# A change to a kernel

A Trainium2 kernel in raw Bass. Each change is traced through the code before it is run; then its result is given, and at the end why.

## The kernel

This version passes the check below. Parts that the changes do not touch are left out, as marked.

~~~python
import itertools
from contextlib import ExitStack
import concourse.bass as bass
from concourse import mybir
ALU = mybir.AluOpType
ACT = mybir.ActivationFunctionType
AXX = mybir.AxisListType.X
F32 = mybir.dt.float32
F32R = mybir.dt.float32r
BF16 = mybir.dt.bfloat16
I32 = mybir.dt.int32
U32 = mybir.dt.uint32
ds = bass.ds
P = 128
LN_EPS = 1e-5
CAPACITY_FACTOR = 1.25
TOP_K = 2
GN = 8
GROUPS = P // GN
# ... lines 20 to 24 left out
SG = GROUPS // STEPS
SC = SG * CPG
PAIR = 2
HALF = 64
BOTH = HALF + ROWS
# ... lines 30 to 35 left out
GCH = 35
GFIRST, GCYCLE = (5,), 4
RING = 9
# ... lines 39 to 43 left out
def gnn_ffn_kernel(nc, a, out, E):
    x, src, dst, pairs = a["x"], a["src"], a["dst"], a["pairs"]
    N, D = out.shape
    NX, _, F = a["W1"].shape
    T = -(-N // P)
    REST = N - (T - 1) * P
    KD, KF = D // P, F // P
# ... lines 51 to 68 left out
    GT = 3
    NG = (T - 1) // GT
    HELD, FIRST, SQUARED, FIX_FROM, EARLY = 24, 12, 22, 22, 16
    FIX_ENDS = [min(HELD, max(0, t + 1 - FIX_FROM)) for t in range(T)]
    ROOT_AT, KEY_AT = 13, 7
    SPLIT = HELD + 3
    HOT_AT, COUNT_AT = SPLIT + 1, SPLIT + 6
# ... lines 76 to 84 stand in the diff
    ND, NGATH, ITEMS = len(DENSE), len(GATHERED), GCH + 1
    NP = (ND + 1) // 2
    def even_runs(cols):
        at = 0
        while at < len(cols):
# ... lines 90 to 94 left out
    def picks(cols, every):
        for r in range(every):
            for at, n, col, step in even_runs(cols[r::every]):
                first = r + at * every
# ... lines 99 to 104 left out
    LAST = (ND - 1) % 2
    assert DENSE[ND - 3:] == [T - 3, T - 2, T - 1] and NGATH % len(GFIRST) == 0 and ROWS <= HALF
    def items(i, s):
        lo = FROM
# ... lines 109 to 116 left out
        m, lo, hi = items(i, s)
# ... lines 118 to 126 left out
    with ExitStack() as ctx:
        def sb(name, shape, dt=F32):
            return ctx.enter_context(nc.sbuf_tensor(name, shape, dt))
        def sem(name):
            return ctx.enter_context(nc.semaphore(name))
        x_parts = [(0, 4), (4, 12), (12, 24), (24, 36), (36, T)]
        ident = sb("ident", [P, P])
# ... lines 134 to 138 left out
        ones = sb("ones", [P, P])
# ... lines 140 to 175 left out
        scale = sb("scale", [P, T])
# ... lines 177 to 180 left out
        rstd = sb("rstd", [P, T])
        shift = sb("shift", [P, T])
# ... lines 183 to 189 left out
        route = sb("route", [1, 12, NX])
        route_ix = sb("route_ix", [1, 8], U32)
        zmean = sb("zmean", [P, KD])
# ... lines 193 to 205 stand in the diff
            def take(name, shape, dt=F32):
                size = 2 if dt == BF16 else WORD
                for n in shape[1:]:
                    size *= n
                t = nc.alloc_sbuf_tensor_at(name, shape, dt, offset=place_at[0])
                place_at[0] += -(-size // 64) * 64
# ... lines 212 to 222 stand in the diff
        total = room("total", [T, BOTH])
        cut = room("cut", [BOTH, NCUT, T])
# ... lines 225 to 228 left out
        block_key = room("block_key", [BOTH, NP])
        turned_x = room("turned_x", [P, 2, D])
# ... lines 231 to 245 stand in the diff
        fall = room("fall", [P, 1])
        iota_wide = room("iota_wide", [P, KEYS])
# ... lines 248 to 255 left out
        low_i = room("low_i", [P, COLS], I32)
        high_i = room("high_i", [P, COLS], I32)
# ... lines 258 to 264 stand in the diff
        hit = room("hit", [P, T, NRANGE])
        cand = room("cand", [P, T, NRANGE])
# ... lines 267 to 271 left out
        block_node = room("block_node", [P, T])
        table = room("table", [1, 3, T], I32)
# ... lines 274 to 289 stand in the diff
        b2w = room("b2w", [P, D])
        stf = room("stf", [P, GT, 6])
# ... lines 292 to 298 left out
        adj_ps, acc, zsum, rt_ps = banks[0:SG], banks[4:6], banks[6], banks[7]
# ... lines 300 to 304 left out
        zt_ps, h1_ps, y_ps = banks[0:2], banks[2:6], banks[6:8]
# ... lines 306 to 355 left out
        row_used = sem("row_used")
# ... lines 357 to 367 left out
        acc_ready = sem("acc_ready")
# ... lines 369 to 389 left out
        slot_free = sem("slot_free")
        zsum_ready = sem("zsum_ready")
# ... lines 392 to 398 stand in the diff
        x1b_first = sem("x1b_first")
        w2_in = [sem(f"w2_in{k}") for k in range(TOP_K)]
        w_split = sem("w_split")
        x1_in = [sem(f"x1_in{k}") for k in range(2)]
        shift_ready = sem("shift_ready")
        z_made = sem("z_made")
        prep = sem("prep")
        z_turned = sem("z_turned")
        zh_kept = sem("zh_kept")
        zl_kept = sem("zl_kept")
        h1_made = sem("h1_made")
        g_made = sem("g_made")
        gl_made = sem("gl_made")
# ... lines 412 to 419 left out
        N_WEIGHTS = 16 * 4
        N_LATE = 16 * 3
# ... lines 422 to 428 stand in the diff
        def hold(eng, semaphore, value):
            eng.wait_ge(semaphore, value)
            if not isinstance(value, int):
                eng.sem_inc(held, 1)
# ... lines 433 to 436 left out
        def sums_free(eng, d):
            eng.wait_ge(epi, d * EPI + (2 * EPI + 2))
# ... lines 439 to 446 left out
        def tab_made(eng):
            eng.wait_ge(lo_made, T - HELD)
            eng.wait_ge(lo_fixed, HELD)
        def is_dense(eng):
            eng.wait_ge(flag_ready, 1)
            return eng.value_load(flag[0:1, 0:1], min_val=0, max_val=EDGES + CPG * T * ROWS + T) == 0
        def by_runs(eng):
            eng.wait_ge(runs_flag_ready, 1)
            return eng.value_load(runs_flag[0:1, 0:1], min_val=0, max_val=EDGES + P * SEGS) == 0
        def block_edges(eng, d):
            return (eng.value_load(table[0:1, 0, ds(d, 1)], min_val=0, max_val=EDGES),
                    eng.value_load(table[0:1, 1, ds(d, 1)], min_val=1, max_val=MAXB),
# ... lines 459 to 470 stand in the diff
        def _(sp):
            sp.sem_inc(res_free, 2)
            sp.dma_start(dst_all[:, 0:COLS], dst[0:EDGES].rearrange("(p c) -> p c", p=P)).then_inc(edges_in, 16)
            with nc.allow_non_contiguous_dma(reason="the edge after each partition's last, once"):
# ... lines 475 to 486 left out
            def load_list(m):
                at = sp.value_load(list_starts[0:1, m:m + 1], min_val=0, max_val=2 * EDGES)
                sp.dma_start(lists[:, m % 2, :, :], pairs.rearrange("e s -> (e s)")[ds(at, 2 * P * GCH)].rearrange("(p c s) -> p c s", c=GCH, s=2)).then_inc(list_in[m % 2], 16)
            with sp.If(is_dense(sp)):
# ... lines 491 to 502 left out
                for d in range(T):
# ... lines 504 to 507 left out
                    if d in GATHERED[:NGATH - 2]:
                        m = GATHERED.index(d)
                        sp.wait_ge(row_used, (m + 1) * GCH)
                        load_list(m + 2)
                    if d == GATHERED[-1]:
                        sp.wait_ge(row_used, NGATH * GCH)
# ... lines 514 to 518 left out
            with sp.Else():
# ... lines 520 to 524 left out
                with sp.Fori(0, T) as d:
                    start, n, first = block_edges(sp, d)
                    with sp.Fori(0, n) as j:
                        b = first + j
                        at = nc.s_assert_within(start + j * BATCH, 0, EDGES, skip_runtime_bounds_check_because="a block's last batch starts before its last edge")
                        def edges(t, lo, hi):
                            return t[ds(at, BATCH)].rearrange("(p u) -> p u", u=U)[:, lo:hi]
                        for h, (lo, hi) in enumerate(PARTS):
                            sp.wait_ge(slot_free, b * U + hi)
                            sp.dma_start(src_ix[h][:, :], edges(src, lo, hi)).then_inc(src_in[h], 16)
# ... lines 535 to 543 stand in the diff
            def stored(kk, times):
                hold(sp, res_stored[kk], times * 16)
# ... lines 546 to 558 left out
        def _(pool):
            g = nc.gpsimd
            pool.sem_inc(x1_out, 2)
            pool.sem_inc(prep, 2 * PREP)
# ... lines 563 to 587 left out
            for i, node in enumerate(CUTS):
                cols = below[:, i, :].rearrange("p (j g) -> p j g", g=GROUPS)
                g.affine_select(out=cols, in_=cols, compare_op=ALU.is_gt, fill=0.0, base=node,
                                pattern=[[0, 2 * HALF // GROUPS], [GN, GROUPS]], channel_multiplier=-1).then_inc(consts, 1)
            def load_tile(d, k):
                g.dma_start(xin[:, k, :], x[ds(d * P, P), :]).then_inc(tile_in[k], 16)
# ... lines 594 to 596 left out
            def store_x1(d, k):
                hold(pool, epi, d * EPI + (2 * EPI + 5))
                g.dma_start(x1_dram[ds(d * P, P), :], x1[:, k, :]).then_inc(x1_stored[k], 16)
# ... lines 600 to 605 stand in the diff
            with pool.If(is_dense(pool)):
# ... lines 607 to 615 left out
                def gather(n):
# ... lines 617 to 621 left out
                    if n >= RING:
                        pool.wait_ge(row_used, n - RING + 1)
# ... lines 624 to 627 left out
                def ends(i):
# ... lines 629 to 635 left out
                    if i == FROM - 2:
                        for n in range(RING):
                            gather(n)
                pool.wait_ge(starts_ready, N_STARTS)
                for q in range(3):
# ... lines 641 to 651 stand in the diff
                    g.iota(buf[:, :], pattern, base=0, channel_multiplier=m, allow_small_or_imprecise_dtypes=True).then_inc(g_consts, 1)
                pool.wait_ge(table_ready, 1)
                pool.wait_ge(h_stored, 16)
                def gathers(d):
                    load_tile(d, 0)
                    _, n, first = block_edges(pool, d)
# ... lines 658 to 669 left out
                with pool.Fori(0, T) as d:
# ... lines 671 to 686 stand in the diff
            def powers(gr):
# ... lines 688 to 699 left out
        def _(dve):
# ... lines 701 to 711 left out
            dve.sem_inc(zl_kept, KD)
# ... lines 713 to 768 left out
            with dve.If(by_runs(dve)):
                for c in range(RSTEPS):
                    k, cols = c % 2, slice(c * SC, (c + 1) * SC)
# ... lines 772 to 932 left out
            with dve.If(is_dense(dve)):
# ... lines 934 to 1007 left out
                between = {}
# ... lines 1009 to 1029 left out
            with dve.Else():
# ... lines 1031 to 1079 left out
                def gathered_block(d, nodes):
                    _, n, first = block_edges(dve, d)
                    with dve.Fori(0, n) as j:
# ... lines 1083 to 1085 left out
                        v.tensor_scalar(dst_loc[:, :], dst_ix[:, :], block_node[:, ds(d, 1)], None, ALU.subtract).then_inc(loc_ready, 1)
# ... lines 1087 to 1100 left out
            rs = [0]
            def rstep(ins):
                rs[0] += 1
                ins.then_inc(rt, 1)
            def rsettled():
                dve.wait_ge(rt, rs[0])
            def row(i, n=NX):
# ... lines 1108 to 1113 stand in the diff
            rstep(v.scalar_tensor_tensor(out=row(0), in0=rt_ps[0:1, 0:NX], scalar=-1.0, in1=br[:, :], op0=ALU.mult, op1=ALU.subtract))
# ... lines 1115 to 1120 stand in the diff
            rstep(v.tensor_scalar(row(2), row(10), cell(2), float(N), ALU.mult, ALU.mult))
            rstep(v.tensor_scalar(row(1), row(10), cell(2), None, ALU.mult))
            rsettled()
            rstep(v.reciprocal(row(3), row(2)))
            rsettled()
            rstep(v.tensor_scalar(row(4), row(3), CAP, 1.0, ALU.mult, ALU.min))
            rsettled()
            rstep(v.scalar_tensor_tensor(out=row(5), in0=row(1), scalar=-1.0, in1=row(4), op0=ALU.mult, op1=ALU.mult))
            rsettled()
            rstep(v.tensor_reduce(cell(3), row(5), AXX, ALU.min))
            assert rs[0] == ROUTE_EXP[1]
            dve.wait_ge(rt_act, 2)
            rstep(v.max(row(7), row(6)))
# ... lines 1134 to 1159 stand in the diff
                    v.tensor_tensor(gl[:, k, c, 0:n], gf[:, c % GF, 0:n], gh[:, k, c, 0:n].bitcast(F32), ALU.subtract).then_inc(gl_made, 1)
            def bc(row, n):
                return row[:, :].rearrange("p (o d) -> p o d", o=1).to_broadcast([P, n, D])
            def prepare(g, k, n):
                dve.wait_ge(done, g * (2 * GT) + 2 * GT)
                dve.wait_ge(z_made, g * GT + n)
                v.tensor_tensor(zb[:, k, 0:n, :], zf[:, k, 0:n, :], bc(b2w, n), ALU.add).then_inc(prep, 1)
                v.tensor_tensor(x1b[:, k, 0:n, :], x1f[:, k, 0:n, :], bc(beta_bc, n), ALU.add).then_inc(prep, 1)
            def out_stats(g, k, m):
# ... lines 1169 to 1171 left out
                dve.wait_ge(prep, g * PREP + (2 * PREP + 1))
                dve.wait_ge(done, t * 2 + (2 * GT + 2))
                y = y_ps[(k * GT + m) % 2]
                v.tensor_tensor(pre[:, m, :], y[:, 0:D], zb[:, k, m, :], ALU.add).then_inc(norm, 1)
# ... lines 1176 to 1182 left out
                v.tensor_scalar(vare[:, ds(t, 1)], mvf[:, m, 1:2], LN_EPS, None, ALU.add).then_inc(norm, 1)
            def out_end(g, k, m):
                t = g * GT + m
                v.scalar_tensor_tensor(out=pre[:, m, :], in0=pre[:, m, :], scalar=mvf[:, m, 0:1], in1=gamma_bc[:, :],
                                       op0=ALU.subtract, op1=ALU.mult).then_inc(done, 1)
                dve.wait_ge(pow_ready, t + 1)
                dve.wait_ge(done, t * 2 + (4 * GT + 1))
                dve.wait_ge(prep, g * PREP + (2 * PREP + 2))
# ... lines 1191 to 1193 left out
            def output(g, k, n, between=None):
                out_stats(g, k, 0)
                if between:
                    between()
                for m in range(1, n):
# ... lines 1199 to 1214 stand in the diff
            rsettled()
            rstep(v.scalar_tensor_tensor(out=b2w[:, :], in0=b2e[:, 1, :], scalar=wts[:, 1:2], in1=b2w[:, :],
                                         op0=ALU.mult, op1=ALU.add))
# ... lines 1218 to 1224 stand in the diff
            assert rs[0] == ROUTE_END
            dve.wait_ge(z_made, GT)
            v.tensor_tensor(zb[:, 0, :, :], zf[:, 0, :, :], bc(b2w, GT), ALU.add).then_inc(prep, PREP)
# ... lines 1228 to 1240 left out
        def _(act):
            s = nc.scalar
            act.sem_inc(bank_kept, SG)
            act.sem_inc(zh_kept, KD)
# ... lines 1245 to 1248 left out
            s.activation(unused_rise[:, :], rise[:, :], ACT.Relu, scale=-1.0, accum_out=fall[:, :]).then_inc(fall_made, 1)
# ... lines 1250 to 1268 left out
            def tile_step(t, then=None):
# ... lines 1270 to 1276 left out
                if t == HELD - 2:
                    act.wait_ge(root_in, 2)
                    s.activation(sd1[:, FIRST:T], scale[:, FIRST:T], ACT.Sqrt).then_inc(root_made, 1)
                for i in range(FIX_ENDS[t - 1] if t else 0, FIX_ENDS[t]):
                    fix(i)
                if t == ROOT_AT:
                    act.wait_ge(deg_kept, 1)
                    s.activation(sd[:, :], deg_sb[:, :], ACT.Sqrt, bias=ones[:, 0:1]).then_inc(root_made, 1)
                    act.wait_ge(root_in, 1)
                    s.activation(sd1[:, 0:FIRST], scale[:, 0:FIRST], ACT.Sqrt).then_inc(root_made, 1)
                if t == KEY_AT:
                    act.wait_ge(iota_made, 3)
                    s.copy(iota_key[:, :, :], iota_wide[:, :].rearrange("p (n o) -> p n o", o=1).to_broadcast([P, KEYS, PAIR])).then_inc(key_made, 1)
# ... lines 1290 to 1293 left out
            def last_tiles(between):
                for t in range(SPLIT, T):
                    tile_step(t, between.get(t))
            def deviation(d):
# ... lines 1298 to 1303 stand in the diff
                    s.copy(turned[:, q % 2, :, :].rearrange("p v r -> p (v r)"), edge_ps).then_inc(turned_kept, 1)
                def keep_counts(b, k, s_):
                    for j in range(SG // 2):
                        act.wait_ge(bank_ready, b * (STEPS * SG) + (s_ * SG + 2 * j + 2 + 2 * SG))
                        at = (s_ * SG + 2 * j) * GN
                        s.copy(adj[k][:, :].rearrange("p (q n) -> p q n", n=P)[:, :, at:at + 2 * GN].rearrange("p q (b n) -> p q b n", b=2),
# ... lines 1310 to 1314 left out
                def hot_rows(i, s_):
                    made = chunks(i, s_) if i < ND else []
                    for n in made:
# ... lines 1318 to 1320 left out
                        if n >= RING:
                            act.wait_ge(row_used, n - RING + 1)
                        s.activation(hot_row[:, u, :], iota[:, :], ACT.Square, bias=own_dst[:, c:c + 1]).then_inc(squared, 1)
                    if made:
                        act.wait_ge(squared, made[-1] + 1)
                        first, n = made[0] % RING, len(made)
                        for lo, hi in ((first, min(first + n, RING)), (0, max(first + n - RING, 0))):
                            if hi > lo:
                                hot = hot_row[:, lo:hi, :].rearrange("p u n -> p (u n)")
                                s.activation(hot, hot.bitcast(F32), ACT.Relu, scale=-1.0, bias=ones[:, 0:1]).then_inc(hot_row_made, hi - lo)
# ... lines 1331 to 1345 left out
                keep_first(GROUPS - 1)
                for b in range(1, ND):
# ... lines 1348 to 1374 stand in the diff
                        act.wait_ge(y_made, g * GT + GT)
                    act.wait_ge(h1_made, g * CF + (c + 1))
                    bias = b1e[:, c // KF, c % KF:c % KF + 1]
# ... lines 1378 to 1395 stand in the diff
            gelus(0, 0, GT * P, range(2, CF))
            act.wait_ge(rt, ROUTE_WTS)
            for k in range(TOP_K):
                act.wait_ge(w2_in[k], 16)
                s.activation(W2h[:, k, :, :], W2e[:, k, :, :], ACT.Copy, scale=wts[:, k:k + 1]).then_inc(w_split, 1)
            half = CF // 2
# ... lines 1402 to 1413 left out
        def _(pe):
            mm = nc.tensor.matmul
# ... lines 1416 to 1419 left out
            pe.sem_inc(z_turned, 2)
# ... lines 1421 to 1423 left out
            for q in range(KD):
                last = mm(cum_ps[:, 0:D], ones[:, :], W[:, q, 1:D + 1], start=(q == 0), stop=(q == KD - 1))
            last.then_inc(w_mean, 1)
            def turn_x(t):
# ... lines 1428 to 1432 left out
                for q in range(KD):
                    last = nc.tensor.transpose(turn_ps[t % 2][:, q * P:(q + 1) * P], xs[:, t, q * P:(q + 1) * P], ident[:, :])
                last.then_inc(x_turned, 1)
            def make_h(t):
# ... lines 1437 to 1441 left out
                for q in range(KD):
                    last = mm(h_ps[t % 2][:, 0:D + 1], xT[t % 4][:, q * P:(q + 1) * P], W[:, q, :], start=(q == 0), stop=(q == KD - 1))
# ... lines 1444 to 1458 left out
            with pe.If(by_runs(pe)):
                for c in range(RSTEPS):
                    k = c % 2
                    pe.wait_ge(ones_ready, c * 2 + 2)
                    for q in range(SC):
                        last = mm(deg[:, 0:T], hot_src[:, k, :, q], hot_run[k][:, q // PAIR, :, q % PAIR],
# ... lines 1465 to 1469 left out
            with pe.Else():
                pe.wait_ge(consts, N_CONSTS)
                mm(deg[:, 0:T], zero[:, :], zero[:, 0:T], start=True, stop=True)
                def count(c, k):
                    pe.wait_ge(ones_ready, c * 2 + 2)
                    for q in range(SC):
                        last = mm(deg[:, 0:T], hot_src[:, k, :, q], hot_blk[k][:, :, q], start=False, stop=True, skip_group_check=True)
# ... lines 1477 to 1486 left out
            mm(cum_ps[0:T, 0:BOTH], deg_sb[:, :], ones[:, 0:BOTH], start=True, stop=True).then_inc(cum_made, 1)
# ... lines 1488 to 1490 left out
            for i in range(NCUT):
                last = mm(off_ps[0:BOTH, i * T:(i + 1) * T], below[:, i, 0:BOTH], deg_sb[:, :], start=False, stop=True, skip_group_check=True)
            last.then_inc(off_made, 1)
# ... lines 1494 to 1497 left out
            mm(flag_ps[0:1, 0:1], lost[0:ROWS, :], ones[0:ROWS, 0:1], start=False, stop=True).then_inc(flag_made, 1)
            tiles(at + 4, SPLIT)
            pe.wait_ge(weights_in, N_WEIGHTS)
            def logits():
                pe.wait_ge(rt, 1)
                for q in range(KD):
                    last = mm(rt_ps[0:1, 0:NX], zmean[:, q:q + 1], Wr[:, q, :], start=(q == 0), stop=(q == KD - 1))
                last.then_inc(rt_pe, 1)
            def zacc_sums():
                mm(zsum[:, 0:KD], ones[:, :], shift_sum[:, :].to_broadcast([P, KD]), start=True, stop=True, skip_group_check=True)
                for q in range(KD):
                    mm(zsum[:, q:q + 1], zacc[:, q * P:(q + 1) * P], ones[:, 0:1], start=False, stop=True, skip_group_check=True)
            def last_shift():
                pe.wait_ge(shift_ready, 3)
                mm(zsum[:, 0:KD], ones[0:REST, :], shift[0:REST, T - 1:T].to_broadcast([REST, KD]), start=False, stop=True, skip_group_check=True).then_inc(zsum_ready, 1)
# ... lines 1513 to 1518 stand in the diff
                    pe.wait_ge(decoded, q * 4 + 5)
                    if q:
                        pe.wait_ge(turned_kept, q)
                    for i, row in enumerate((place_row, key_row)):
                        last = mm(edge_ps[:, i * BOTH:(i + 1) * BOTH], row[:, :], order[:, :], start=True, stop=True)
                    last.then_inc(edges_turned, 1)
                def count_edges(b, s):
                    kk = s % 2
                    pe.wait_ge(hot_ready, b * ((1 + CPG) * STEPS) + (1 + CPG) * (s + 1))
                    for g in range(SG):
                        pe.wait_ge(bank_kept, b * (STEPS * SG) + (s * SG + g + 1))
                        for j, (lo, hi) in enumerate(WIN):
                            last = mm(adj_ps[g][:, lo:hi], hot_src[:, kk, :, j * SG + g], hot_win[kk][j][:, g // PAIR, :, g % PAIR],
                                      start=(j == 0), stop=True, skip_group_check=True)
                        last.then_inc(bank_ready, 1)
                def count_first(i):
# ... lines 1535 to 1538 left out
                    for j, (lo, hi) in enumerate(WIN):
                        last = mm(first_ps[i % 3][:, lo:hi], hot_src[:, s % 2, :, j * SG + g], hot_win[s % 2][j][:, g // PAIR, :, g % PAIR],
                                  start=(j == 0), stop=True, skip_group_check=True)
                    last.then_inc(bank_ready, 1)
                def add_rows(i, lo, hi):
                    k, d = i % 2, DENSE[i]
                    order_of = [q for q in range(T) if q != d] + [d]
                    for at in range(lo, hi):
# ... lines 1547 to 1549 left out
                        last = mm(acc[k][:, :], adj[k][:, q * P:(q + 1) * P], tab[:, q, :], start=(at == 0), stop=(at == T - 1), skip_group_check=True)
# ... lines 1551 to 1553 left out
                def add_gathered(i, s):
                    m, lo, hi = items(i, s)
                    for j in range(lo, hi):
# ... lines 1557 to 1561 left out
                        if j < GCH:
                            pe.wait_ge(hot_row_made, n + 1)
                            pe.wait_ge(row_in[n % RING], n // RING * 16 + 16)
                            mm(acc_row[:, :], hot_row[:, n % RING, :], row[:, n % RING, :], start=(j == 0), stop=False, skip_group_check=True).then_inc(row_used, 1)
                        else:
                            mm(acc_row[:, :], ident_r[:, :], tab[:, GATHERED[m], :], start=False, stop=True, skip_group_check=True).then_inc(acc_ready, 1)
# ... lines 1568 to 1587 left out
                        count_first(t - COUNT_AT)
                tab_made(pe)
# ... lines 1590 to 1595 stand in the diff
                zacc_sums()
                pe.wait_ge(epi, (T + 2) * EPI)
                for q in range(KD):
                    mm(zsum[:, q:q + 1], x1[0:REST, (T - 1) % 2, q * P:(q + 1) * P], rstd[0:REST, T - 1:T], start=False, stop=True, skip_group_check=True)
# ... lines 1600 to 1602 left out
            with pe.Else():
# ... lines 1604 to 1607 left out
                for k in range(2):
                    last = nc.tensor.transpose(lim_ps[k][0:T, 0:P], lim[:, k, :], ident[:, :])
                last.then_inc(lim_turned, 1)
                pe.wait_ge(g_pro, G_SPAN)
                for k, (col, mat) in enumerate(((0, ident[0:T, 0:T]), (3, ident[0:T, 0:T]), (3, before[:, 0, :]))):
                    last = mm(table_ps[k], span[:, col:col + 1], mat, start=True, stop=True)
                last.then_inc(table_made, 1)
                pe.wait_ge(table_ready, 1)
                with pe.Fori(0, T) as d:
                    _, n, first = block_edges(pe, d)
                    pe.wait_ge(epi, d * EPI + EPI + 2)
                    mm(acc[0][:, :], ident_r[:, :], tile(tab, d), start=True, stop=True)
                    with pe.Fori(0, n) as j:
                        b = first + j
                        for u in range(U):
                            pe.wait_ge(onehot_ready, b * U + (u + 1 + U))
                            pe.wait_ge(rows_in[u], (b + 1) * 16)
# ... lines 1625 to 1654 stand in the diff
            def output(g, k, n, between=None):
                pe.wait_ge(rt, ROUTE_END)
                pe.wait_ge(gl_made, g * CF + (CF + GF))
                for m in range(n):
                    if m == 1 and between:
# ... lines 1660 to 1662 left out
                    for c in range(CF):
                        mm(y[:, 0:2 * D], gh[:, k, c, m * P:(m + 1) * P], W2s[:, c // KF, c % KF, :, :].rearrange("p h d -> p (h d)"),
                           start=(c == 0), stop=False, skip_group_check=True)
                        last = mm(y[:, 0:D], gl[:, k, c, m * P:(m + 1) * P], W2h[:, c // KF, c % KF, :],
                                  start=False, stop=(c == CF - 1), skip_group_check=True)
# ... lines 1668 to 1679 stand in the diff
            output(1, 1, GT, lambda: turn_z(3, 1, GT))
            with pe.Fori(1, NG // 2 - 1) as i:
                for k in range(2):
                    hidden(i * 2 + (k + 1), 1 - k, GT * P)
                    output(i * 2 + k, k, GT, lambda: turn_z(i * 2 + (k + 2), k, GT))
# ... lines 1685 to 1718 left out
~~~

## The check

Each version is built for the chip and then run in the instruction-level simulator with its race detector on. The run must end, and the outputs must be finite and agree with the reference within bounds. A version can fail by a data race, a semaphore race, a deadlock, NaN or inf, wrong values, a read of memory that it has not written, or a refusal by the build. The simulator fills memory that was never written with NaN and refuses most reads of bytes that still belong to an earlier tile.

## Change 1, to the kernel above

~~~diff
--- before.py
+++ after.py
@@ -76,9 +76,10 @@
     assert COUNT_AT + GROUPS == T
     assert FIX_ENDS[-1] == HELD and FIX_ENDS[HELD - 1] < FIRST
     ROOT = float(D) ** 0.5
-    WARM = (12, 12, 2)
+    WARM = (9, 8, 4)
     CF = TOP_K * KF
     GF = 4
+    EARLY_W1 = 2
     GATHERED = sorted(d for first in GFIRST for d in range(first, T - 3, GCYCLE))
     FROM = 2
     DENSE = [d for d in range(T) if d not in GATHERED]
@@ -193,13 +194,14 @@
         wts = sb("wts", [P, TOP_K])
         b1e = sb("b1e", [P, TOP_K, KF])
         WORD = 4
-        TAB_AT = nc.sbuf_usable_end - (T * 2 * D + 2 * P * T) * WORD
-        TAB_AT -= TAB_AT % 64
-        ADJ_AT = TAB_AT + T * 2 * D * WORD
-        REGION_END = ADJ_AT + 2 * P * T * WORD
-        RING_AT = TAB_AT - RING * (2 * D + P) * WORD - 2 * GCH * 2 * WORD - 64
+        ADJ_AT = nc.sbuf_usable_end - (T * 2 * D + 2 * P * T) * WORD
+        ADJ_AT -= ADJ_AT % 64
+        TAB_AT = ADJ_AT + 2 * P * T * WORD
+        REGION_END = TAB_AT + T * 2 * D * WORD
+        W1_AT = ADJ_AT - EARLY_W1 * KD * F * WORD
+        assert (NX - EARLY_W1) * KD * F <= P * T and LAST == 1
+        RING_AT = ADJ_AT - RING * (2 * D + P) * WORD - 2 * GCH * 2 * WORD - 64
         RING_AT -= RING_AT % 64
-        print("SB", nc.sbuf_base, RING_AT, TAB_AT)
         assert nc.sbuf_base <= RING_AT, (nc.sbuf_base, RING_AT)
         def tenants(at, end=REGION_END):
             place_at = [at]
@@ -212,11 +214,11 @@
                 assert place_at[0] <= end
                 return t
             return take
-        room = tenants(RING_AT, TAB_AT)
+        room = tenants(RING_AT, ADJ_AT)
         row = room("row", [P, RING, 2 * D], F32R)
         hot_row = room("hot_row", [P, RING, P], F32R)
         lists = room("lists", [P, 2, GCH, 2], I32)
-        room = tenants(RING_AT, TAB_AT)
+        room = tenants(RING_AT, ADJ_AT)
         W = room("W", [P, KD, D + 1])
         below = room("below", [P, NCUT, 2 * HALF])
         before = room("before", [T, NCUT, T])
@@ -231,15 +233,17 @@
         iota_blk = room("iota_blk", [P, T, PAIR], BF16)
         xstats = room("xstats", [P, T, 6])
         xmv = room("xmv", [P, T, 2])
-        room = tenants(RING_AT, TAB_AT)
+        W1a = tenants(W1_AT, TAB_AT)("W1a", [P, NX, KD, F])
+        room = tenants(RING_AT, W1_AT)
         gamma_bc, beta_bc = (room(n, [P, D]) for n in ("gamma_bc", "beta_bc"))
         b1_rows = room("b1_rows", [NX * KF, P])
+        x1f, zf = (room(n, [P, 2, GT, D]) for n in ("x1f", "zf"))
         tab = tenants(TAB_AT)("tab", [P, T, 2 * D], F32R)
         room = tenants(ADJ_AT)
         adj = [room(f"adj{k}", [P, P * T], F32R) for k in range(2)]
         xs = tenants(ADJ_AT)("xs", [P, T, D])
         y_tab = tenants(TAB_AT)("y_tab", [P, HELD, 2 * D])
-        room = tenants(TAB_AT + EARLY * 2 * D * WORD, ADJ_AT)
+        room = tenants(TAB_AT + EARLY * 2 * D * WORD)
         dst_all = room("dst_all", [P, COLS + 1], I32)
         rise = room("rise", [P, COLS])
         unused_rise = room("unused_rise", [P, COLS], BF16)
@@ -258,7 +262,7 @@
         low7 = room("low7", [P, COLS], BF16)
         high = room("high", [P, COLS], BF16)
         xT = [turned_x[:, 0, :], turned_x[:, 1, :], x1[:, 0, :], x1[:, 1, :]]
-        room = tenants(ADJ_AT)
+        room = tenants(ADJ_AT, TAB_AT)
         rows = room("rows", [P, U, 2 * D])
         onehot = room("onehot", [P, U, P])
         dst_gen = room("dst_gen", [P, COLS], I32)
@@ -274,16 +278,17 @@
         src_ix = [room(f"src_ix{h}", [P, hi - lo], I32) for h, (lo, hi) in enumerate(PARTS)]
         dst_ix = room("dst_ix", [P, U], I32)
         dst_loc = room("dst_loc", [P, U])
-        room = tenants(TAB_AT)
-        W1e = room("W1e", [P, TOP_K, KD, F])
+        room = tenants(ADJ_AT)
+        gl = room("gl", [P, 2, CF, GT * P], F32R)
+        assert 2 * CF * GT * P >= (NX - EARLY_W1) * KD * F
         W2e = room("W2e", [P, TOP_K, KF, D])
         W1h, W1l = (room(n, [P, TOP_K, KD, F], F32R) for n in ("W1h", "W1l"))
         W2s = room("W2s", [P, TOP_K, KF, 2, D], F32R)
         W2h, W2l = W2s[:, :, :, 0, :], W2s[:, :, :, 1, :]
         zTh, zTl = (room(n, [P, 2, KD, GT * P], F32R) for n in ("zTh", "zTl"))
-        gh, gl = (room(n, [P, 2, CF, GT * P], F32R) for n in ("gh", "gl"))
+        gh = room("gh", [P, 2, CF, GT * P], F32R)
         gf = room("gf", [P, GF, GT * P])
-        x1f, zf, zb, x1b = (room(n, [P, 2, GT, D]) for n in ("x1f", "zf", "zb", "x1b"))
+        zb, x1b = (room(n, [P, 2, GT, D]) for n in ("zb", "x1b"))
         pre = room("pre", [P, GT, D])
         res = room("res", [P, 2, D])
         b2e = room("b2e", [P, TOP_K, D])
@@ -392,7 +397,7 @@
         rt = sem("rt")
         rt_pe = sem("rt_pe")
         rt_act = sem("rt_act")
-        w1_in = [sem(f"w1_in{k}") for k in range(TOP_K)]
+        w1_in = sem("w1_in")
         b1_turned = sem("b1_turned")
         b1_ready = sem("b1_ready")
         b2_in = [sem(f"b2_in{k}") for k in range(TOP_K)]
@@ -422,7 +427,8 @@
         EPI = 8
         NORM = 5
         PREP = 2
-        ROUTE_IX, ROUTE_W, ROUTE_WTS, ROUTE_W1, ROUTE_B2, ROUTE_END = 12, 16, 17, 19, 21, 23
+        ROUTE_IX, ROUTE_W, ROUTE_W1, ROUTE_WTS, ROUTE_B2, ROUTE_END = 12, 18, 20, 21, 23, 25
+        LOW_W1 = (15, 19)
         ROUTE_EXP = (3, 10, 14)
         G_LIM, G_SPAN = 9, 15
         block = ctx.enter_context(nc.Block())
@@ -459,12 +465,14 @@
                     eng.value_load(table[0:1, 2, ds(d, 1)], min_val=0, max_val=MAXB * T))
         def x1_group(g, n):
             return x1_dram[ds(g * (GT * P), n * P), :].rearrange("(t p) d -> p t d", p=P)
-        def load_W1(eng, k):
+        def chosen(eng, k):
+            return eng.value_load(route_ix[0:1, k:k + 1], min_val=0, max_val=NX - 1)
+        HALF_F = [slice(h * F // 2, (h + 1) * F // 2) for h in range(2)]
+        def first_layer(e, cols):
+            return W1a[:, ds(e, 1), :, cols].rearrange("p o k f -> p (o k) f")
+        def load_W2(eng, k):
             eng.wait_ge(rt, ROUTE_IX)
-            e = eng.value_load(route_ix[0:1, k:k + 1], min_val=0, max_val=NX - 1)
-            eng.dma_start(W1e[:, k, :, :], a["W1"][ds(e, 1), :, :].rearrange("e (k p) f -> p (e k) f", p=P)).then_inc(w1_in[k], 16)
-            return e
-        def load_W2(eng, k, e):
+            e = chosen(eng, k)
             eng.dma_start(b2e[:, k, :], a["b2"][ds(e, 1), :].to_broadcast([P, D])).then_inc(b2_in[k], 16)
             eng.dma_start(W2e[:, k, :, :], a["W2"][ds(e, 1), :, :].rearrange("e (k p) d -> p (e k) d", p=P)).then_inc(w2_in[k], 16)
         @block.sync
@@ -535,9 +543,7 @@
                             if h == 0:
                                 sp.wait_ge(dst_free, b + 1)
                                 sp.dma_start(dst_ix[:, :], edges(dst, 0, U)).then_inc(dst_in, 16)
-            e = load_W1(sp, 0)
-            sp.wait_ge(w1_in[1], 16)
-            load_W2(sp, 0, e)
+            load_W2(sp, 0)
             def store(t, kk, n):
                 sp.wait_ge(done, t * 2 + (2 * GT * 2 + 2))
                 sp.dma_start(out[ds(t * P, n), :], res[0:n, kk, :]).then_inc(res_stored[kk], 16)
@@ -600,6 +606,9 @@
             def finish_x1(k, stored):
                 hold(pool, x1_stored[k], stored)
                 pool.sem_inc(x1_out, 1)
+            def load_W1(lo, hi):
+                for e in range(lo, hi):
+                    g.dma_start(W1a[:, e, :, :], a["W1"][e, :, :].rearrange("(k p) f -> p k f", p=P)).then_inc(w1_in, 16)
             def load_x1():
                 for k in range(2):
                     g.dma_start(x1f[:, k, :, :], x1_group(k, GT)).then_inc(x1_in[k], 16)
@@ -641,11 +650,14 @@
                     load_edges(q)
                 for i in range(ND):
                     ends(i)
-                pool.wait_ge(acc_ready, T)
+                pool.wait_ge(row_used, NGATH * GCH)
+                load_W1(0, EARLY_W1)
                 for d in (2 * GT - 2, 2 * GT - 1):
                     landed, value = x1_landed(d)
                     pool.wait_ge(landed, value)
                 load_x1()
+                pool.wait_ge(acc_ready, T - 1)
+                load_W1(EARLY_W1, NX)
             with pool.Else():
                 tab_made(pool)
                 for buf, pattern, m in ((gpos, [[RANGE, NRANGE]], COLS), (block_node, [[P, T]], 0), (batch_starts, [[BATCH, MAXB]], 0)):
@@ -671,16 +683,16 @@
                     gathers(d)
                 pool.wait_ge(acc_ready, T)
                 pool.wait_ge(x1_out, T + 2)
+                load_W1(0, NX)
                 load_x1()
             def power(t):
                 hold(pool, norm, t * NORM + 3 * NORM)
                 g.tensor_tensor(rstdf[:, ds(t, 1)], vare[:, ds(t, 1)], neg_half[:, :], ALU.pow).then_inc(pow_ready, 1)
-            e = load_W1(pool, 1)
+            load_W2(pool, 1)
             pool.wait_ge(x1_out, T + 2)
             pool.wait_ge(x1b_first, 1)
             hold(pool, z_made, GT)
             g.dma_start(x1f[:, 0, :, :], x1_group(2, GT)).then_inc(x1_in[0], 16)
-            load_W2(pool, 1, e)
             def load_next(gr, k, n):
                 hold(pool, prep, gr * PREP + 3 * PREP)
                 g.dma_start(x1f[:, k, 0:n, :], x1_group(gr + 2, n)).then_inc(x1_in[k], 16)
@@ -1108,6 +1120,17 @@
                 return route[0:1, i, 0:n]
             def cell(i):
                 return route[0:1, 8, i:i + 1]
+            def low_z(g, k, n, q):
+                dve.wait_ge(zh_kept, g * KD + (KD + q + 1))
+                v.tensor_tensor(zTl[:, k, q, 0:n], zt_ps[q][:, 0:n], zTh[:, k, q, 0:n].bitcast(F32), ALU.subtract).then_inc(zl_kept, 1)
+            def split_z(g, k, n):
+                for q in range(KD):
+                    low_z(g, k, n, q)
+            def low_W1(k, e):
+                for h, cols in enumerate(HALF_F):
+                    dve.wait_ge(w_split, 2 * k + h + 1)
+                    rstep(v.tensor_tensor(W1l[:, k, :, cols], first_layer(e, cols), W1h[:, k, :, cols].bitcast(F32), ALU.subtract))
+            low_z(0, 0, GT * P, 0)
             dve.wait_ge(zsum_ready, 1)
             rstep(v.tensor_scalar(zmean[:, :], zsum[:, 0:KD], 1.0 / N, None, ALU.mult))
             dve.wait_ge(rt_pe, 1)
@@ -1115,6 +1138,7 @@
             rsettled()
             rstep(v.tensor_reduce(cell(0), row(0), AXX, ALU.min))
             assert rs[0] == ROUTE_EXP[0]
+            low_z(0, 0, GT * P, 1)
             dve.wait_ge(rt_act, 1)
             rstep(v.reciprocal(cell(2), cell(1)))
             rsettled()
@@ -1134,26 +1158,25 @@
             rsettled()
             rstep(v.max_index(route_ix[:, :], row(7), row(6)))
             assert rs[0] == ROUTE_IX
+            rsettled()
+            e0 = chosen(dve, 0)
             rstep(v.reciprocal(cell(5), cell(4)))
             rsettled()
             rstep(v.tensor_scalar(row(9, TOP_K), row(7, TOP_K), cell(5), -1.0, ALU.mult, ALU.mult))
-            assert rs[0] == ROUTE_EXP[2]
+            assert rs[0] == ROUTE_EXP[2] and rs[0] + 1 == LOW_W1[0]
+            low_W1(0, e0)
+            e1 = chosen(dve, 1)
             dve.wait_ge(rt_act, 3)
             rstep(v.reciprocal(cell(7), cell(6)))
             rsettled()
             rstep(v.tensor_scalar(row(11, TOP_K), row(10, TOP_K), cell(7), None, ALU.mult))
             assert rs[0] == ROUTE_W
-            dve.wait_ge(rt_pe, 2)
-            rstep(v.tensor_copy(wts[:, :], rt_ps[:, 64:64 + TOP_K]))
-            rsettled()
             dve.wait_ge(b1_turned, 1)
-            for k in range(TOP_K):
-                e = dve.value_load(route_ix[0:1, k:k + 1], min_val=0, max_val=NX - 1)
+            for k, e in enumerate((e0, e1)):
                 v.tensor_copy(b1e[:, k, :], zsum[:, ds(e * KF + P, KF)]).then_inc(b1_ready, 1)
-            def split_z(g, k, n):
-                for q in range(KD):
-                    dve.wait_ge(zh_kept, g * KD + (KD + q + 1))
-                    v.tensor_tensor(zTl[:, k, q, 0:n], zt_ps[q][:, 0:n], zTh[:, k, q, 0:n].bitcast(F32), ALU.subtract).then_inc(zl_kept, 1)
+            assert rs[0] + 1 == LOW_W1[1]
+            low_W1(1, e1)
+            assert rs[0] == ROUTE_W1 and TOP_K == 2
             def split_g(g, k, n, tiles=range(CF)):
                 for c in tiles:
                     dve.wait_ge(g_made, g * (2 * CF) + (2 * c + 10))
@@ -1199,16 +1222,15 @@
                     out_stats(g, k, m)
                     out_end(g, k, m - 1)
                 out_end(g, k, n - 1)
-            split_z(0, 0, GT * P)
             dve.wait_ge(x1_in[0], 16)
             dve.wait_ge(late_in, N_LATE)
             v.tensor_tensor(x1b[:, 0, :, :], x1f[:, 0, :, :], bc(beta_bc, GT), ALU.add).then_inc(x1b_first, 1)
-            for k in range(TOP_K):
-                dve.wait_ge(w_split, k + 1)
-                rstep(v.tensor_tensor(W1l[:, k, :, :], W1e[:, k, :, :], W1h[:, k, :, :].bitcast(F32), ALU.subtract))
-            assert rs[0] == ROUTE_W1 and TOP_K == 2
             split_g(0, 0, GT * P, range(2))
             split_z(1, 1, GT * P)
+            dve.wait_ge(rt_pe, 2)
+            rstep(v.tensor_copy(wts[:, :], rt_ps[:, 64:64 + TOP_K]))
+            assert rs[0] == ROUTE_WTS
+            rsettled()
             for k in range(TOP_K):
                 dve.wait_ge(b2_in[k], 16)
             rstep(v.tensor_scalar(b2w[:, :], b2e[:, 0, :], wts[:, 0:1], None, ALU.mult))
@@ -1218,7 +1240,7 @@
             assert rs[0] == ROUTE_B2
             split_g(0, 0, GT * P, range(2, CF))
             for k in range(TOP_K):
-                dve.wait_ge(w_split, TOP_K + k + 1)
+                dve.wait_ge(w_split, 2 * TOP_K + k + 1)
                 rstep(v.scalar_tensor_tensor(out=W2l[:, k, :, :], in0=W2e[:, k, :, :], scalar=wts[:, k:k + 1],
                                              in1=W2h[:, k, :, :].bitcast(F32), op0=ALU.mult, op1=ALU.subtract))
             dve.wait_ge(x1b_first, 1)
@@ -1298,6 +1320,22 @@
                 act.wait_ge(epi, d * EPI + (2 * EPI + 7))
                 s.copy(mean[:, ds(d, 1)], mvb[:, 0:1]).then_inc(sd2_made, 1)
                 s.activation(sd[:, 0:1], mvb[:, 1:2], ACT.Sqrt, bias=eps[:, :]).then_inc(sd2_made, 1)
+            def normalise_again(g, k, n, loaded, first=0):
+                act.wait_ge(x1_in[k], loaded)
+                act.wait_ge(z_turned, g + 1)
+                act.wait_ge(prep, g * PREP + PREP)
+                for m in range(first, n):
+                    t = g * GT + m
+                    s.activation(zf[:, k, m, :], x1f[:, k, m, :], ACT.Identity, scale=rstd[:, ds(t, 1)], bias=shift[:, ds(t, 1)]).then_inc(z_made, 1)
+            def keep_z(g, k, n):
+                act.wait_ge(z_turned, g + 3)
+                for q in range(KD):
+                    s.copy(zTh[:, k, q, 0:n], zt_ps[q][:, 0:n]).then_inc(zh_kept, 1)
+            def first_groups():
+                act.wait_ge(shift_ready, 1)
+                normalise_again(0, 0, GT, 16)
+                normalise_again(1, 1, GT, 16)
+                keep_z(0, 0, GT * P)
             with act.If(is_dense(act)):
                 def keep_edges(q):
                     act.wait_ge(edges_turned, q + 2)
@@ -1348,27 +1386,18 @@
                     counts(b)
                 deviation(T - 3)
                 deviation(T - 2)
+                first_groups()
                 act.wait_ge(epi, (T - 1) * EPI + (2 * EPI + 7))
                 s.activation(sd[:, 0:1], mvb[:, 1:2], ACT.Sqrt, bias=eps[:, :]).then_inc(sd2_made, 1)
             with act.Else():
                 last_tiles({})
                 with act.Fori(0, T) as d:
                     deviation(d)
+                first_groups()
             def exponents(i, out, in_, n, least, total_at):
                 act.wait_ge(rt, ROUTE_EXP[i])
                 s.activation(route[0:1, out, 0:n], route[0:1, in_, 0:n], ACT.Exp, bias=least, scale=-1.0,
                              accum_out=route[0:1, 8, total_at:total_at + 1]).then_inc(rt_act, 1)
-            def normalise_again(g, k, n, loaded, first=0):
-                act.wait_ge(x1_in[k], loaded)
-                act.wait_ge(z_turned, g + 1)
-                act.wait_ge(prep, g * PREP + PREP)
-                for m in range(first, n):
-                    t = g * GT + m
-                    s.activation(zf[:, k, m, :], x1f[:, k, m, :], ACT.Identity, scale=rstd[:, ds(t, 1)], bias=shift[:, ds(t, 1)]).then_inc(z_made, 1)
-            def keep_z(g, k, n):
-                act.wait_ge(z_turned, g + 3)
-                for q in range(KD):
-                    s.copy(zTh[:, k, q, 0:n], zt_ps[q][:, 0:n]).then_inc(zh_kept, 1)
             def gelus(g, k, n, tiles):
                 for c in tiles:
                     if c == 0:
@@ -1378,18 +1407,17 @@
                     s.activation(gh[:, k, c, 0:n], h1_ps[c % 4][:, 0:n], ACT.Gelu, bias=bias).then_inc(g_made, 1)
                     act.wait_ge(gl_made, g * CF + (c + 1))
                     s.activation(gf[:, c % GF, 0:n], h1_ps[c % 4][:, 0:n], ACT.Gelu, bias=bias).then_inc(g_made, 1)
+            def high_W1(k, e):
+                for cols in HALF_F:
+                    s.copy(W1h[:, k, :, cols], first_layer(e, cols)).then_inc(w_split, 1)
             exponents(0, 10, 0, NX, route[0:1, 8, 0:1], 1)
-            act.wait_ge(shift_ready, 3)
-            normalise_again(0, 0, GT - 1, 16)
             exponents(1, 6, 5, NX, route[0:1, 8, 3:4], 4)
-            normalise_again(0, 0, GT, 16, GT - 1)
+            act.wait_ge(w1_in, NX * 16)
+            act.wait_ge(rt, ROUTE_IX)
+            high_W1(0, chosen(act, 0))
             exponents(2, 10, 9, TOP_K, route[0:1, 9, 0:1], 6)
             s.activation(sd1[:, 0:1], eps[:, :], ACT.Gelu)
-            keep_z(0, 0, GT * P)
-            normalise_again(1, 1, GT, 16)
-            for k in range(TOP_K):
-                act.wait_ge(w1_in[k], 16)
-                s.copy(W1h[:, k, :, :], W1e[:, k, :, :]).then_inc(w_split, 1)
+            high_W1(1, chosen(act, 1))
             act.wait_ge(b1_ready, TOP_K)
             gelus(0, 0, GT * P, range(2))
             keep_z(1, 1, GT * P)
@@ -1513,6 +1541,14 @@
             def stay_warm(n):
                 for _ in range(n):
                     mm(banks[2][:, :], hot_src[:, 0, :, 0], hot_key[:, 0, 0:512], start=True, stop=True)
+            def turn_z(g, k, n):
+                pe.wait_ge(z_made, g * GT + n)
+                pe.wait_ge(zh_kept, g * KD + KD)
+                pe.wait_ge(zl_kept, g * KD + KD)
+                for m in range(n):
+                    for q in range(KD):
+                        last = nc.tensor.transpose(zt_ps[q][:, m * P:(m + 1) * P], zf[:, k, m, q * P:(q + 1) * P], ident[:, :])
+                last.then_inc(z_turned, 1)
             pe.wait_ge(flag_ready, 1)
             with pe.If(is_dense(pe)):
                 def turn_edges(q):
@@ -1590,6 +1626,7 @@
                 pe.wait_ge(bank_kept, SG + GROUPS)
                 for i in range(ND):
                     window(i)
+                turn_z(0, 0, GT)
                 stay_warm(WARM[0])
                 pe.wait_ge(zsum_done, T + 1)
                 pe.wait_ge(shift_ready, 2)
@@ -1625,30 +1662,27 @@
                             mm(acc[0][:, :], onehot[:, u, :], rows[:, u, :], start=False, stop=True, skip_group_check=True).then_inc(slot_free, 1)
                     pe.wait_ge(slot_free, (first + n + 1) * U)
                     pe.sem_inc(acc_ready, 1)
+                turn_z(0, 0, GT)
                 pe.wait_ge(zsum_done, T + 2)
                 pe.wait_ge(shift_ready, 2)
                 zacc_sums()
                 last_shift()
                 logits()
-            def turn_z(g, k, n):
-                pe.wait_ge(z_made, g * GT + n)
-                pe.wait_ge(zh_kept, g * KD + KD)
-                pe.wait_ge(zl_kept, g * KD + KD)
-                for m in range(n):
-                    for q in range(KD):
-                        last = nc.tensor.transpose(zt_ps[q][:, m * P:(m + 1) * P], zf[:, k, m, q * P:(q + 1) * P], ident[:, :])
-                last.then_inc(z_turned, 1)
-            def hidden(g, k, n):
+            def hidden(g, k, n, between=None):
                 pe.wait_ge(zl_kept, g * KD + 2 * KD)
                 for e in range(TOP_K):
-                    pe.wait_ge(w_split, e + 1)
+                    if e and between:
+                        between()
                     for f in range(KF):
                         c = e * KF + f
+                        half, opens = f * 2 // KF, f % (KF // 2) == 0
+                        if opens:
+                            pe.wait_ge(w_split, 2 * e + half + 1)
                         pe.wait_ge(g_made, g * (2 * CF) + (2 * c + 2))
                         terms = [(W1h, z, q) for q in range(KD) for z in (zTh, zTl)] + [(W1l, zTh, q) for q in range(KD)]
                         for i, (w, z, q) in enumerate(terms):
-                            if f == 0 and i == 2 * KD:
-                                pe.wait_ge(rt, ROUTE_WTS + 1 + e)
+                            if opens and i == 2 * KD:
+                                pe.wait_ge(rt, LOW_W1[e] + half)
                             last = mm(h1_ps[c % 4][:, 0:n], w[:, e, q, f * P:(f + 1) * P], z[:, k, q, 0:n],
                                       start=(i == 0), stop=(i == len(terms) - 1))
                         last.then_inc(h1_made, 1)
@@ -1668,12 +1702,12 @@
                     last.then_inc(y_made, 1)
             pe.wait_ge(late_in, N_LATE)
             nc.tensor.transpose(zsum[:, P:P + NX * KF], b1_rows[:, :], ident[0:NX * KF, 0:NX * KF]).then_inc(b1_turned, 1)
-            turn_z(0, 0, GT)
-            pe.wait_ge(rt, ROUTE_W)
-            mm(rt_ps[:, 64:64 + TOP_K], ones[0:1, :], route[0:1, 11, 0:TOP_K], start=True, stop=True).then_inc(rt_pe, 1)
             turn_z(1, 1, GT)
             stay_warm(WARM[2])
-            hidden(0, 0, GT * P)
+            def share_weights():
+                pe.wait_ge(rt, ROUTE_W)
+                mm(rt_ps[:, 64:64 + TOP_K], ones[0:1, :], route[0:1, 11, 0:TOP_K], start=True, stop=True).then_inc(rt_pe, 1)
+            hidden(0, 0, GT * P, share_weights)
             hidden(1, 1, GT * P)
             output(0, 0, GT, lambda: turn_z(2, 0, GT))
             hidden(2, 0, GT * P)
~~~

### Trace

1. Inventory, in diff order.
- `WARM` becomes (9, 8, 4); `EARLY_W1 = 2` is new.
- The `adj` and `tab` regions swap places. `W1_AT` and `W1a` (all NX first layers) are new, and the ring room ends at `ADJ_AT`.
- `x1f`, `zf` move to the ring area. `gl` moves to `ADJ_AT`, and `W1e` goes.
- One `w1_in` replaces two. The `ROUTE_*` values are renumbered and `LOW_W1` is new.
- SP drops its W1 load. Pool loads all W1 early, and its `load_W2` moves up.
- DVE: `low_z`, `low_W1`, `e0`, `e1`; the `wts` copy comes later.
- ACT: `first_groups`, `high_W1`.
- PE: `turn_z(0, 0)` early, `hidden` waits in halves, `share_weights` inside `hidden`.

2. Shapes. `y[:, 0:2 * D]` in one bank and `zt_ps = banks[0:2]` fit D=256, KD=2. `COUNT_AT + GROUPS == T` gives 33+16, so T=49. GT=3, NG=16. `v.max` over `row(6)` suggests NX=8. F is not printed; F=512 makes KF=4, CF=8. With those, `(NX - 2)*KD*F` = 6144 ≤ 6272 and `2*CF*GT*P` = 6144 ≥ 6144, so both asserts hold, the second exactly.

3. Ring room bytes. `ADJ_AT - RING_AT` is at least 23040+1120+64 = 24224 (`2*GCH*2*4` = 560, so correctly 23040+560+64 = 23664, rounded up to at most 23727). `W1_AT` lies 8192 below `ADJ_AT`, leaving at least 15472. gamma, beta 2048, `b1_rows` 512, `x1f` 6144 and `zf` 6144 make 14848, which fits.

4. Region bytes from `ADJ_AT`: gl ends 24576, W2e 32768, W1h 40960, W1l 49152, W2s 65536, zTh 71680, zTl 77824, gh 102400, gf 108544, zb/x1b 120832, then pre, res, b2e. The end is 150528. `W1a` runs over -8192..24576, so it touches gl only and not W2e. `adj[0]` is 0..25088, `adj[1]` is 25088..50176, and `tab` starts at 50176.

5. Does the early W1 load hit live ring data? Experts 0 and 1 cover exactly the 8192 bytes under `ADJ_AT`: part of `row`, then `hot_row` and `lists`. `pool.wait_ge(row_used, NGATH * GCH)` comes first. Each `row_used` follows a matmul that read its row and its hot row, and a gathered row implies that its index list was consumed. `x1f`, loaded next, sits under the same wait.

6. Experts 2..7 overwrite 0..24576, inside `adj[0]`. The wait is `acc_ready` ≥ 48. GATHERED is 5, 9, ..., 45 (11 blocks), so ND=38 and the last dense block uses `adj[37 % 2]` = `adj[1]`. The missing increment is the last dense block's, because 45 < 48 and PE matmuls complete in program order. The last reader of `adj[0]` is done.

7. Gather branch: `rows`, `onehot` and the rest lie in 0..50176. `load_W1(0, NX)` follows `acc_ready` T and `x1_out` T+2, after the last matmul on them.

8. Is `tab` overwritten by early z? zTh lies 15360 bytes into `tab` (tiles 7 to 10), and `keep_z(0, 0, ...)` now runs before the last epilogue ends. It waits `z_turned` ≥ 3, which starts at 2; the third comes from `turn_z(0, 0, GT)`, behind all `window(i)` on PE. In the other branch it follows the whole `Fori`. zTl waits on `zh_kept`, so it is later still.

9. PSUM banks 0 and 1 at the early `turn_z`: these are also `adj_ps`. PE waits `z_made` ≥ 3, and ACT makes that after its last `counts(b)` copies in a FIFO queue. The copies have left the banks. `low_z` q=0 reads bank 0 after `zh_kept` 3 while ACT may copy bank 1: different banks.

10. Could `first_groups` hang? ACT waits `shift_ready` 1, `x1_in` 16, `z_turned` 1 and 2 (starts 2) and 3, `prep` 2 and 4 (starts 4). In the dense branch Pool's loads sit behind the stores of blocks 4 and 5 (`2 * GT - 2` and `2 * GT - 1`), not behind that of block 48; the deferred ACT square root answers block 48's `+7`. So those stores do not need that root. PE's `(T + 2) * EPI` wait comes after its `turn_z`. The DVE lines that raise `shift_ready` are left out; the printed PE waits use 2 for the sum and 3 for the last tile, so 1 would have to cover the first six columns and arrive before the last root. The printed lines do not contradict this.

11. `rt` counts: IX 12; reciprocal 13; scale 14 = `ROUTE_EXP[2]`; `low_W1(0)` 15, 16; 17; 18 = `ROUTE_W`; `low_W1(1)` 19, 20 = `ROUTE_W1`; wts 21; b2w 22, 23; W2l 24, 25. All asserts agree. PE waits 15, 16, 19, 20 by half. `w_split`: W1 gives 1..4 and W2 gives 5, 6; DVE waits on the same numbers, PE on 1..4.

12. Cycle through `share_weights`? PE does c=0..3 on the seeded `g_made` (needs 2, 4, 6, 8), then waits `rt` 18 with DVE past `rt_act` 3. ACT gives that after `high_W1(0)`. DVE reaches `rt_pe` 2 after `split_g` c=0, 1 (hidden tiles of e=0) and `split_z(1, 1)`, which needs `turn_z(1, 1)`, issued before `hidden`. c=4 needs `g_made` 10, from gelu 0. Gelu 6 needs `gl_made` 7, after DVE passes b2w; PE has signalled by then. No cycle.

13. `gl` over W1a: DVE writes gl in `split_g` after its own `low_W1(1)`, which waited on ACT's `w_split` 4. Both readers are finished. W2e and W1h lie over `adj[1]`; both wait `rt` ≥ 12, behind `zsum_ready`.

14. `route_ix` is read on DVE after `rsettled()` at 12, and on ACT after `rt` 12. `w1_in` is waited at `NX * 16`, the full count, so partial completions cannot satisfy it. `first_layer` merges a size-1 axis with k, whose strides compose, and partitions stay in dim 0.

15. Group 2's load into `x1f[:, 0]` keeps `z_made` ≥ 3 and `x1b_first`, so both readers precede it. The rt_ps write at column 64 follows DVE's logits read (`rt` 18), and `output` waits `ROUTE_END` before reusing that bank.

16. Weighing: no fault follows from the printed lines. The riskiest new access is zTh written over `tab` while the last block is finishing, closed by `act.wait_ge(z_turned, g + 3)` behind PE's windows. The remaining doubt is the unseen meaning of `shift_ready` 1. A pass is expected.

Verdict before the run: it passes the check (chance of passing: 77 in 100).

### Result

The version failed with a data race.

~~~text
RaceCondition: Single-core race (core 0)
WRITE(gl_117) without proper synchronization with prior op READ(W1a_66) which is DVE instruction #1391, but this WRITE is only synchronized with DVE instructions through #1390.
Prior Instruction I-5016 : DVE TensorTensor out=[dt.float32r@W1l_120_set+1024:[[2048, 128], [512, 2], [1, 256]]] in=[dt.float32@W1a_66_set:R[DVE_tmp_5021][[8192, 128], [512, 2], [1, 256]], dt.float32@W1h_119_set+1024:[[2048, 128], [512, 2], [1, 256]]] op=AluOpType.subtract  update:S[rt]++1
Current Instruction I-5035 : DVE TensorTensor wait:S[g_made]>=10 out=[dt.float32r@gl_117_set:[[6144, 128], [1, 384]]] in=[dt.float32@gf_125_set:[[1536, 128], [1, 384]], dt.float32@gh_124_set:[[6144, 128], [1, 384]]] op=AluOpType.subtract  update:S[gl_made]++1
~~~

## Trying a fix

The message says that DVE's write of `gl`, behind `g_made` ≥ 10, is not ordered after DVE instruction #1391, a read of `W1a`. Offset 1024 in `W1l` is k=1 and the run of 256 is its first half: `low_W1(1, e1)` at `rt` 19. The last `rsettled()` before it waits for 17. ACT's `b1_ready` wait carries the order through both `b1e` copies, hence #1390, and no further. Step 13 took issue order for completion. The change set this off by placing `gl` over `W1a` from `ADJ_AT` on. DVE must wait for its own `rt` 20 before `split_g`. One `rsettled()` after `low_W1(1, e1)` covers both halves and every later `gl` write. The k=0 halves, 15 and 16, are already covered by the wait for 17.

~~~diff
--- before.py
+++ after.py
@@ -1178,4 +1178,5 @@
             low_W1(1, e1)
             assert rs[0] == ROUTE_W1 and TOP_K == 2
+            rsettled()
             def split_g(g, k, n, tiles=range(CF)):
                 for c in tiles:
~~~

The new wait for `rt` 20 puts all four `W1a` reads before `gl` is written. Both awaited increments are already issued and need only `w_split` 3 and 4, so no cycle arises; no count or address moves, and increment 21 comes after the wait. ACT's reads of `W1a` are ordered by those `w_split` waits. The remaining risk is a second overlap hidden behind the first, in the later groups or in the gather branch. Chance of passing: 86 in 100.

The patched version passed the check.

The run confirms that the missing order was DVE's own. It does not show the two halves' reads apart, and the patched version was not run on a chip. The patch cures the fault that the checker reports and keeps the whole change. The wait also holds back the `x1b` add, which touches neither `gl` nor `W1a`. The line directly before `split_g(0, 0, GT * P, range(2))` is another place, after that add.

## Why change 1 failed

The rule is the race detector's, and the message shows it: a write over bytes that an earlier compute instruction read must be ordered by a wait or an explicit drain, even when both are on DVE.

In the original kernel `W1e` and `gl` were separate allocations in the one room at `TAB_AT`, so no such overlap existed.

On a chip, likely only the checker objects. The Trainium skill's Vector engine page describes a pipeline flush. Its measured hazard is a stale read after a write, and one intervening DVE op removed it. Here the order is write after read, with the `x1b` add between. This exact case was not run.

The trace in hindsight. Step 13 went wrong: "DVE writes gl in `split_g` after its own `low_W1(1)`, which waited on ACT's `w_split` 4. Both readers are finished." `w_split` 4 proves that ACT's reads ended, and says nothing of DVE's own.

The printed code shows the gap. `low_W1` reports through `rstep` to `rt`, and in the failing version no `rsettled()` stands between `assert rs[0] == ROUTE_W1 and TOP_K == 2` and `split_g`. The waits there are `x1_in[0]`, `late_in` and then `g_made`. The only `rt` value that PE's first hidden tile waits for is `LOW_W1[0]`, so `g_made` carries nothing about the reads for k=1. The kernel's habit of calling `rsettled()` between dependent DVE steps signals that same-engine order on DVE needs a wait or an explicit drain.

Step 4 had the byte overlap right. The message's patterns confirm KD=2 and F=512, and with them its `W1a` row of 8192 gives NX=8. Step 13 also places `W2e` over `adj[1]` only, while by step 4's numbers its first 512 bytes lie in `adj[0]`; the wait behind `zsum_ready` covers both. Step 16 inherits the error by stating that no fault follows and by ranking `zTh` over `tab` as riskiest.

To carry over. When a relayout makes an SBUF buffer share bytes with another, list every reader and writer of the old bytes, those on the new writer's own engine included, and find the wait or explicit drain that proves each finished. A wait that the reader itself passed before reading does not.
